# A change to a kernel

A Trainium2 kernel in Tile for eight cores. Each change is traced through the code before it is run; then its result is given, and at the end why.

## The inputs

From the reference program:

~~~python
kernel_name = 'mk_sandwich_d1_jaxref_r8_631e5f'
~~~

The reference program's inputs, by name, type and shape, before any split over the cores:

~~~text
L0_attn_x: bfloat16 [4, 512, 256]
L0_attn_Wq1: bfloat16 [256, 128]
L0_attn_Wq2: bfloat16 [128, 512]
L0_attn_Wk1: bfloat16 [256, 128]
L0_attn_Wk2: bfloat16 [128, 512]
L0_attn_Wv: bfloat16 [256, 512]
L0_attn_Wo: bfloat16 [512, 256]
L0_attn_norm_w: bfloat16 [512]
L0_ffn_W1: bfloat16 [6, 1024, 256]
L0_ffn_B1: bfloat16 [6, 1024]
L0_ffn_W2: bfloat16 [6, 256, 1024]
L0_ffn_B2: bfloat16 [6, 256]
L0_ffn_LN_G: bfloat16 [5, 256]
L0_ffn_LN_B: bfloat16 [5, 256]
~~~

## The kernel

This version passes the check below.

~~~python
import numpy as np
import concourse.bass as bass
from concourse import mybir
from concourse.masks import make_identity
AF = mybir.ActivationFunctionType
ALU = mybir.AluOpType
BF = mybir.dt.bfloat16
F32 = mybir.dt.float32
CORES = ("core_a", "core_b", "hbm")
HALO = 64
NT = HALO + 256
D = 256
NB = 6
def input_shard_spec():
    return {
        "L0_attn_x": (("core_a", "core_b"), None, None),
        "L0_ffn_W1": (None, CORES, None),
        "L0_ffn_W2": (None, None, CORES),
        "L0_ffn_B1": (None, CORES),
    }
PW = 512
SH = 0.5
def kernel(tc, ins, outs):
    nc = tc.nc
    groups = [list(range(8))]
    x = ins["L0_attn_x"]
    out = outs[0]
    mask_src = nc.inline_tensor(
        np.concatenate([np.zeros((128, 1)), np.ones((128, 1))]).astype(np.float32), name="halo_mask")
    with (
        tc.sbuf_pool(name="const", bufs=1) as cp,
        tc.sbuf_pool(name="work", bufs=2) as wp,
        tc.psum_pool(name="ps", bufs=2) as pp,
    ):
        def ph(name="h"):
            return pp.tile([128, 512], F32, tag="h", name=name, bufs=4)
        def py(name="y"):
            return pp.tile([128, 512], F32, tag="y", name=name)
        def pt(dtype=F32, name="t"):
            return pp.tile([128, 512 if dtype == F32 else 1024], dtype, tag="t", name=name)
        half = nc.sync.partition_id() % 2
        x_sb = cp.tile([128, 2, D], BF, name="x_sb")
        x_h = cp.tile([128, D], BF, name="x_h")
        mask = cp.tile([128, 1], F32, name="mask")
        w1s = cp.tile([128, NB, D], BF, name="w1s")
        w2s = cp.tile([128, 2, NB, 128], BF, name="w2s")
        wk1 = cp.tile([128, 2, 128], BF, name="wk1")
        wq1 = cp.tile([128, 2, 128], BF, name="wq1")
        wk2 = cp.tile([128, 512], BF, name="wk2")
        wq2 = cp.tile([128, 512], BF, name="wq2")
        wv = cp.tile([128, 2, 512], BF, name="wv")
        wo = cp.tile([128, 4, D], BF, name="wo")
        prm = cp.tile([32, 128], BF, name="prm")
        gbc = cp.tile([128, 5 * D], BF, name="gbc")
        brow = cp.tile([128, NB * D], BF, name="brow")
        hlf = cp.tile([128, 1], F32, name="hlf")
        warm = cp.tile([128, 1], F32, name="warm")
        nc.vector.memset(hlf[:], 0.5)
        nc.vector.memset(prm[:], 0.0)
        nc.vector.memset(brow[:].bitcast(F32), 0.0)
        nc.vector.memset(brow[64:65, 0:D], 1.0)
        lnb, lng = ins["L0_ffn_LN_B"].rearrange("(o n) d -> o (n d)", o=1), ins["L0_ffn_LN_G"].rearrange("(o n) d -> o (n d)", o=1)
        nc.gpsimd.dma_start(out=brow[0:1, :], in_=ins["L0_ffn_B2"].rearrange("(o n) d -> o (n d)", o=1))
        nc.gpsimd.dma_start(out=brow[32:33, D:], in_=lnb)
        nc.gpsimd.dma_start(out=brow[64:65, D:], in_=lng)
        nc.sync.dma_start(out=x_sb[:], in_=x[0, bass.ds(half * 256, 256), :].rearrange("(t p) d -> p t d", p=128))
        nc.sync.dma_start(out=x_h[0:HALO, :], in_=x[0, bass.ds(half * (256 - HALO), HALO), :])
        nc.sync.dma_start(out=mask[:], in_=mask_src[bass.ds(half * 128, 128), :])
        nc.scalar.dma_start(out=wk1[:], in_=ins["L0_attn_Wk1"].rearrange("(c p) m -> p c m", p=128))
        nc.scalar.dma_start(out=prm[0:6, :], in_=ins["L0_ffn_B1"][:, :])
        nc.scalar.dma_start(out=prm[6:16, :], in_=ins["L0_ffn_LN_G"].rearrange("n (r p) -> (n r) p", p=128))
        nc.scalar.dma_start(out=prm[16:20, :], in_=ins["L0_attn_norm_w"].rearrange("(r p) -> r p", p=128))
        nc.scalar.dma_start(out=wk2[:], in_=ins["L0_attn_Wk2"][:, :])
        nc.scalar.dma_start(out=wq1[:], in_=ins["L0_attn_Wq1"].rearrange("(c p) m -> p c m", p=128))
        nc.scalar.activation(warm[:], hlf[:], AF.Sigmoid)
        nc.sync.dma_start(out=wv[:], in_=ins["L0_attn_Wv"].rearrange("(c p) m -> p c m", p=128))
        nc.sync.dma_start(out=wq2[:], in_=ins["L0_attn_Wq2"][:, :])
        nc.sync.dma_start(out=w1s[:], in_=ins["L0_ffn_W1"].rearrange("n h d -> h n d"))
        nc.sync.dma_start(out=gbc[:], in_=lng.partition_broadcast(128))
        nc.sync.dma_start(out=wo[:], in_=ins["L0_attn_Wo"].rearrange("(c p) m -> p c m", p=128))
        for c in range(2):
            nc.sync.dma_start(out=w2s[:, c], in_=ins["L0_ffn_W2"][:, c * 128:(c + 1) * 128, :].rearrange("n d h -> d n h"))
        ident = cp.tile([128, 128], BF, name="ident")
        make_identity(nc, ident[:])
        nhalf = cp.tile([128, 1], F32, name="nhalf")
        nc.gpsimd.memset(nhalf[:], -0.5)
        mv3 = [cp.tile([128, 2], F32, name=f"mv3_{j}") for j in range(3)]
        bmg = cp.tile([128, NB, D], BF, name="bmg")
        rbc = cp.tile([128, NB, D], F32, name="rbc")
        selb = cp.tile([128, 128], BF, name="selb")
        nc.gpsimd.memset(selb[:], 0.0)
        nc.gpsimd.memset(selb[32:33, :], 1.0 / SH)
        nc.gpsimd.memset(selb[64:65, :], -1.0)
        ones2 = cp.tile([128, 128], BF, name="ones2")
        nc.gpsimd.memset(ones2[:], 0.0)
        nc.gpsimd.memset(ones2[0:1, :], 1.0)
        nc.gpsimd.memset(ones2[32:33, :], 1.0)
        nc.gpsimd.memset(ones2[64:65, :], -SH)
        stats = []
        for k in range(4):
            st = cp.tile([128, 9], F32, name=f"st{k}")
            nc.gpsimd.memset(st[:, 6:8], 0.0)
            nc.gpsimd.memset(st[:, 8:9], 256 * 1e-5)
            stats.append(st)
        scount = [0]
        def rpow(v):
            r = wp.tile([128, 1], F32, name="rstd", bufs=4)
            nc.gpsimd.tensor_tensor(r[:], v, nhalf[:], op=ALU.pow)
            return r
        def stats_of(src, rows=128, eps=True, mv=None):
            st = stats[scount[0] % 4]
            scount[0] += 1
            if mv is None:
                mv = wp.tile([128, 2], F32, name="mv", bufs=4)[:]
            nc.vector.bn_stats(st[0:rows, 0:6], src)
            nc.vector.bn_aggr(mv[0:rows], st[0:rows, 0:9 if eps else 6])
            return mv
        def normed(src):
            mv = stats_of(src)
            r = rpow(mv[:, 1:2])
            xc = wp.tile([128, D], BF, name="xc", bufs=3)
            nc.vector.tensor_scalar(xc[:], src, mv[:, 0:1], None, op0=ALU.subtract)
            xn = wp.tile([128, D], BF, name="xn", bufs=3)
            nc.vector.tensor_scalar(xn[:], xc[:], r[:], SH, op0=ALU.mult, op1=ALU.add)
            return xn
        def transposed(xn, rows=128):
            p = pt(BF, name="xTp")
            for c in range(2):
                nc.tensor.transpose(p[:, c * 128:c * 128 + rows], xn[0:rows, c * 128:(c + 1) * 128], ident[0:rows, 0:rows])
            return p
        pc = cp.tile([128, 32], F32, name="pc")
        b1c = cp.tile([128, 6], F32, name="b1c")
        negw = cp.tile([128, 4], F32, name="negw")
        wos = cp.tile([128, 4, D], BF, name="wos")
        def params():
            p = pt(BF, name="pT")
            nc.tensor.transpose(p[:, 0:32], prm[:], ident[0:32, 0:32])
            nc.vector.tensor_copy(pc[:], p[:, 0:32])
            nc.vector.tensor_scalar(negw[:], pc[:, 16:20], -1.0, None, op0=ALU.mult)
            nc.vector.tensor_scalar(b1c[:], pc[:, 0:6], 1.0 / (SH * 256), None, op0=ALU.mult)
        mineT = cp.tile([128, NB, PW], BF, name="mineT")
        pieces = [(i, 1) for i in range(NB)]
        every = [cp.tile([128, 8, n * PW], BF, name=f"every{i}") for i, n in pieces]
        wg = cp.tile([128, NB - 1, D], BF, name="wg")
        wn = cp.tile([128, NB, D], BF, name="wn")
        cadd = cp.tile([128, NB], F32, name="cadd")
        def spread(dst, sel, k):
            p = pt(name="spread")
            nc.tensor.matmul(p[:], sel[:], brow[:, k * 512:(k + 1) * 512], start=True, stop=True)
            nc.scalar.copy(dst[:, 2 * k:2 * k + 2, :].rearrange("p n d -> p (n d)"), p[:])
        def gain(i):
            nc.gpsimd.tensor_tensor(wg[:, i - 1, :], w1s[:, i, :], gbc[:, (i - 1) * D:i * D], op=ALU.mult)
        def rowsum(i):
            junk = wp.tile([128, D], BF, name="junkb")
            nc.vector.tensor_tensor_reduce(junk[:], w1s[:, i, :], bmg[:, i, :], op0=ALU.mult, op1=ALU.add,
                                           scale=1.0 / 256, scalar=b1c[:, i:i + 1], accum_out=cadd[:, i:i + 1])
        def shift(i):
            src = w1s[:, 0, :] if i == 0 else wg[:, i - 1, :]
            if i < 2:
                nc.vector.tensor_scalar(wn[:, i, :], src, cadd[:, i:i + 1], None, op0=ALU.add)
            else:
                nc.scalar.activation(wn[:, i, :], src, AF.Identity, bias=cadd[:, i:i + 1])
        def turn(i, cp_eng=None):
            p = pt(BF, name="wT")
            for c in range(2):
                nc.tensor.transpose(p[:, c * 128:(c + 1) * 128], wn[:, i, c * 128:(c + 1) * 128], ident[:])
            for c in range(2):
                nc.tensor.transpose(p[:, 256 + c * 128:256 + (c + 1) * 128], w2s[:, c, i, :], ident[:])
            (cp_eng or nc.scalar.copy)(mineT[:, i, :], p[:, 0:512])
        def send(cc, k):
            s, n = pieces[k]
            cc.remote_dma_broadcast_einops(
                every[k][:], mineT[:, s:s + n, :].rearrange("p n f -> p (n f)"), remote_sem=cc.sems[k],
                repeat="R p f -> S p R f")
        xnT = cp.tile([128, 2, NT], BF, name="xnT")
        k1T = cp.tile([128, NT], BF, name="k1T")
        q1T = cp.tile([128, 256], BF, name="q1T")
        def prelude():
            w = ph(name="warmup")
            for c in range(16):
                nc.tensor.matmul(w[:, 0:128], ident[:], ident[:], start=True, stop=True)
            spread(bmg, selb, 0)
            tiles = [(x_sb[:, 0], 128, HALO), (x_sb[:, 1], 128, HALO + 128), (x_h, HALO, 0)]
            r3 = [cp.tile([128, 1], F32, name=f"r3_{j}") for j in range(3)]
            def bnst(j):
                nc.vector.bn_stats(stats[j][0:tiles[j][1], 0:6], tiles[j][0][0:tiles[j][1], :])
            def bnag(j):
                rows = tiles[j][1]
                nc.vector.bn_aggr(mv3[j][0:rows], stats[j][0:rows])
                nc.gpsimd.tensor_tensor(r3[j][0:rows], mv3[j][0:rows, 1:2], nhalf[0:rows], op=ALU.pow)
            bnst(0)
            bnst(1)
            bnag(0)
            bnst(2)
            bnag(1)
            bnag(2)
            ps = []
            for j, (src, rows, col) in enumerate(tiles):
                xn = wp.tile([128, D], BF, name="xn0", bufs=3)
                if j == 2:
                    nc.vector.tensor_tensor(r3[j][0:rows], r3[j][0:rows], mask[0:rows], op=ALU.mult)
                nc.vector.tensor_scalar(xn[0:rows], src[0:rows, :], mv3[j][0:rows, 0:1], r3[j][0:rows],
                                        op0=ALU.subtract, op1=ALU.mult)
                p = transposed(xn, rows)
                nc.scalar.copy(xnT[:, :, col:col + rows], p[:, 0:256].rearrange("p (c t) -> p c t", c=2)[:, :, 0:rows])
            params()
            spread(bmg, selb, 1)
            rowsum(0)
            shift(0)
            rowsum(1)
            p = py(name="k1p")
            for c in range(2):
                nc.tensor.matmul(p[:, 0:NT], wk1[:, c], xnT[:, c, :], start=c == 0, stop=c == 1)
            nc.scalar.copy(k1T[:], p[:, 0:NT])
            p = py(name="q1p")
            for c in range(2):
                nc.tensor.matmul(p[:, 0:256], wq1[:, c], xnT[:, c, HALO:NT], start=c == 0, stop=c == 1)
            att_k(0)
            att_k(1)
            nc.vector.tensor_copy(q1T[:], p[:, 0:256])
            att_v(0)
            att_qm(0)
        oT = cp.tile([128, 4, 256], BF, name="oT")
        ac = [{} for _ in range(4)]
        def att_v(c):
            cs = slice(c * 128, (c + 1) * 128)
            ac[c]["vp"] = ph(name="vp")
            for e in range(2):
                nc.tensor.matmul(ac[c]["vp"][:, 0:NT], wv[:, e, cs], xnT[:, e, :], start=e == 0, stop=e == 1)
        def att_k(c):
            cs = slice(c * 128, (c + 1) * 128)
            t = ac[c]
            for n in ("f", "a", "kv"):
                t[n] = wp.tile([128, NT], F32, name=n)
            t["h"] = wp.tile([128, NT], BF, name="hscan")
            t["q"] = wp.tile([128, 256], BF, name="q")
            t["sq"] = wp.tile([128, 256], BF, name="sq")
            t["ql"] = wp.tile([128, 256], BF, name="ql")
            ac[c]["kp"] = ph(name="kp")
            nc.tensor.matmul(ac[c]["kp"][:, 0:NT], wk2[:, cs], k1T[:], start=True, stop=True)
        def att_qm(c):
            t = ac[c]
            cs = slice(c * 128, (c + 1) * 128)
            t["qp"] = py(name="qp")
            nc.tensor.matmul(t["qp"][:, 0:256], wq2[:, cs], q1T[:], start=True, stop=True)
        def att_f(c):
            nc.scalar.activation(ac[c]["f"][:], ac[c]["kp"][:, 0:NT], AF.Sigmoid)
        def att_a(c):
            nc.scalar.activation(ac[c]["a"][:], ac[c]["f"][:], AF.Sigmoid)
        def att_q(c):
            nc.scalar.activation(ac[c]["sq"][:], ac[c]["qp"][:, 0:256], AF.Sigmoid)
            nc.scalar.copy(ac[c]["ql"][:], ac[c]["qp"][:, 0:256])
            nc.gpsimd.tensor_tensor(ac[c]["q"][:], ac[c]["sq"][:], ac[c]["ql"][:], op=ALU.mult)
        def att_kv(c):
            nc.vector.scalar_tensor_tensor(ac[c]["kv"][:], ac[c]["a"][:], 1.0, ac[c]["vp"][:, 0:NT],
                                           op0=ALU.subtract, op1=ALU.mult)
        def att_scan(c):
            nc.vector.tensor_tensor_scan(ac[c]["h"][:], ac[c]["a"][:], ac[c]["kv"][:], 0.0, op0=ALU.mult, op1=ALU.add)
        def att_o(c):
            eng = nc.vector if c % 2 else nc.gpsimd
            eng.tensor_tensor(oT[:, c, :], ac[c]["q"][:], ac[c]["h"][:, HALO:NT], op=ALU.mult)
        def fold_wo(c):
            nc.scalar.mul(wos[:, c], wo[:, c], negw[:, c:c + 1])
        x1 = [None, None]
        xT = [None, None]
        def to_xT(j, xn):
            p = transposed(xn)
            t = wp.tile([128, 2, 128], BF, name="xT", bufs=4)
            nc.vector.tensor_copy(t[:].rearrange("p c t -> p (c t)"), p[:, 0:256])
            xT[j] = t
        ypre = [None, None]
        def residual(j, u, i):
            res = wp.tile([128, D], BF, name="res", bufs=3)
            if i == 0:
                nc.gpsimd.tensor_tensor(res[:], u[:], rbc[:, 0, :], op=ALU.add)
            else:
                t = wp.tile([128, D], F32, name="ug")
                nc.gpsimd.tensor_tensor(t[:], u[:], gbc[:, (i - 1) * D:i * D], op=ALU.mult)
                nc.gpsimd.tensor_tensor(res[:], t[:], rbc[:, i, :], op=ALU.add)
            ypre[j] = res
        def attn_mm():
            gps = [(pt(name="gram"), py(name="att")) for _ in range(2)]
            for cs in ((0, 1, 2), (3,)):
                for j, (g, p) in enumerate(gps):
                    js = slice(j * 128, (j + 1) * 128)
                    for c in cs:
                        nc.tensor.matmul(p[:, 0:256], oT[:, c, js], wos[:, c], start=c == 0, stop=c == 3)
                    for c in cs:
                        nc.tensor.matmul(g[:, 0:128], oT[:, c, js], oT[:, c, js], start=c == 0, stop=c == 3)
            return gps
        def attn_out(gps):
            mvs, rs, zs, xcs, xns = [], [], [], [], []
            for g, p in gps:
                mv = wp.tile([128, 2], F32, name="mv", bufs=4)
                nc.vector.bn_stats(stats[2][:, 0:6], p[:, 0:256])
                junk = wp.tile([128, 128], F32, name="junk")
                ms = wp.tile([128, 1], F32, name="ms")
                nc.vector.tensor_tensor_reduce(junk[:], g[:, 0:128], ident[:], op0=ALU.mult, op1=ALU.add,
                                               scale=1.0, scalar=512e-6, accum_out=ms[:])
                nc.vector.bn_aggr(mv[:], stats[2][:, 0:6])
                v2 = wp.tile([128, 1], F32, name="v2")
                nc.vector.scalar_tensor_tensor(v2[:], ms[:], 1e-5 / 512, mv[:, 1:2], op0=ALU.mult, op1=ALU.add)
                rs.append(rpow(v2[:]))
                mvs.append(mv)
            def zsub(j):
                zt = wp.tile([128, D], F32, name="z")
                nc.vector.tensor_scalar(zt[:], gps[j][1][:, 0:256], mvs[j][:, 0:1], None, op0=ALU.subtract)
                zs.append(zt)
            def resid(j):
                x1[j] = cp.tile([128, D], F32, name=f"x1_{j}")
                nc.vector.scalar_tensor_tensor(x1[j][:], zs[j][:], rs[j][:], x_sb[:, j], op0=ALU.mult, op1=ALU.add)
            def bnst(j):
                mvs[j] = wp.tile([128, 2], F32, name="mv", bufs=4)
                nc.vector.bn_stats(stats[j][:, 0:6], x1[j][:])
            def bnag(j):
                nc.vector.bn_aggr(mvs[j][:], stats[j][:])
                rs[j] = rpow(mvs[j][:, 1:2])
            def cent(j):
                xc = wp.tile([128, D], BF, name="xc", bufs=3)
                nc.vector.tensor_scalar(xc[:], x1[j][:], mvs[j][:, 0:1], None, op0=ALU.subtract)
                xcs.append(xc)
            def scal(j):
                xn = wp.tile([128, D], BF, name="xn", bufs=3)
                nc.vector.tensor_scalar(xn[:], xcs[j][:], rs[j][:], SH, op0=ALU.mult, op1=ALU.add)
                xns.append(xn)
            zsub(0)
            resid(0)
            zsub(1)
            bnst(0)
            resid(1)
            bnag(0)
            bnst(1)
            cent(0)
            bnag(1)
            scal(0)
            cent(1)
            scal(1)
            to_xT(0, xns[0])
            to_xT(1, xns[1])
            residual(0, xns[0], 0)
            residual(1, xns[1], 0)
            scount[0] = 2
        o_mine = cp.tile([128, 2, D], BF, name="o_mine")
        o_all = [cp.tile([128, 8, D], BF, name=f"o_all{j}") for j in range(2)]
        def final(j, y):
            mv = stats_of(y[:, 0:256])
            r = rpow(mv[:, 1:2])
            z = wp.tile([128, D], F32, name="z")
            nc.vector.tensor_scalar(z[:], y[:, 0:256], mv[:, 0:1], None, op0=ALU.subtract)
            nc.vector.scalar_tensor_tensor(o_mine[:, j], z[:], r[:], x1[j][:], op0=ALU.mult, op1=ALU.add)
        warm2 = cp.tile([128, 1], F32, name="warm2")
        E = mybir.EngineType
        ENG = {E.PE, E.Activation, E.DVE, E.Pool}
        with tc.collective(replica_groups=groups, shared_outs=[e[:] for e in every], sems=NB) as cc:
            with tc.manual_schedule(engines=ENG):
                prelude()
                gain(1)
                att_f(0)
                att_f(1)
                att_a(0)
                att_a(1)
                att_q(0)
                att_v(1)
                att_qm(1)
                att_kv(0)
                att_scan(0)
                shift(1)
                att_o(0)
                att_kv(1)
                att_scan(1)
                att_q(1)
                att_o(1)
                att_k(2)
                att_f(2)
                att_k(3)
                att_f(3)
                att_v(2)
                att_qm(2)
                att_a(2)
                att_a(3)
                att_v(3)
                att_qm(3)
                att_q(2)
                att_q(3)
                att_kv(2)
                att_scan(2)
                att_kv(3)
                att_o(2)
                att_scan(3)
                att_o(3)
                turn(0)
                send(cc, 0)
                for c in range(4):
                    fold_wo(c)
                turn(1)
                send(cc, 1)
                gain(2)
                gain(3)
                spread(bmg, selb, 2)
                nc.scalar.activation(warm2[:], hlf[:], AF.Gelu)
                rowsum(2)
                hot = ph(name="hot")
                for c in range(12):
                    nc.tensor.matmul(hot[:, 0:128], ident[:], ident[:], start=True, stop=True)
                gps = attn_mm()
                for k in range(3):
                    spread(rbc, ones2, k)
                hot = ph(name="hot")
                for c in range(50):
                    nc.tensor.matmul(hot[:, 0:128], ident[:], ident[:], start=True, stop=True)
                attn_out(gps)
                pend = None
                shift(2)
                gain(4)
                gain(5)
                for i in range(3, NB):
                    rowsum(i)
                    shift(i)
                for s in range(2 * NB):
                    i, j = s // 2, s % 2
                    if j == 0:
                        cc.wait_inc(cc.sems[i], 16, acquire=[every[i][:]])
                    w = every[i]
                    t = xT[j]
                    hT = wp.tile([128, 8, 128], BF, name="hT")
                    for b in range(2):
                        hp = ph(name="hp")
                        for r in range(4):
                            for c in range(2):
                                nc.tensor.matmul(hp[:, r * 128:(r + 1) * 128], w[:, b * 4 + r, c * 128:(c + 1) * 128], t[:, c],
                                                 start=c == 0, stop=c == 1)
                        for r in range(0, 4, 2):
                            nc.scalar.activation(hT[:, b * 4 + r:b * 4 + r + 2].rearrange("p r t -> p (r t)"),
                                                 hp[:, r * 128:(r + 2) * 128], AF.Gelu)
                    y = py(name="yf")
                    nc.tensor.matmul(y[:, 0:256], ident[:], ypre[j][:], start=True, stop=False)
                    for r in range(8):
                        nc.tensor.matmul(y[:, 0:256], hT[:, r], w[:, r, 256:512], start=False, stop=r == 7)
                        if r == 2 and pend is not None:
                            to_xT(1 - j, pend)
                            pend = None
                        if r == 4 and s == 0:
                            turn(2)
                    if s in (1, 2, 3):
                        turn(2 + s)
                    if i < NB - 1:
                        pend = normed(y[:, 0:256])
                        residual(j, pend, i + 1)
                    else:
                        final(j, y)
                    if s in (0, 2, 3, 4):
                        send(cc, {0: 2, 2: 3, 3: 4, 4: 5}[s])
        with tc.collective(replica_groups=groups, shared_outs=[o[:] for o in o_all], sems=2) as cc:
            for j in range(2):
                cc.remote_dma_broadcast_einops(o_all[j][:], o_mine[:, j], remote_sem=cc.sems[j], repeat="R p f -> S p R f")
            for j in range(2):
                cc.wait_inc(cc.sems[j], 16, acquire=[o_all[j][:]])
        ov = out.rearrange("b (h t p) d -> t p (b h) d", t=2, p=128)
        for j in range(2):
            nc.sync.dma_start(out=ov[j], in_=o_all[j][:])
~~~

## The check

Each version is built for the chip and then run in the instruction-level simulator with its race detector on. The run must end, and the outputs must be finite and agree with the reference within bounds. A version can fail by a data race, a semaphore race, a deadlock, NaN or inf, wrong values, a read of memory that it has not written, or a refusal by the build. The simulator fills memory that was never written with NaN and refuses most reads of bytes that still belong to an earlier tile. Tile gives a tile its slot at its first write; tiles of one tag take their slots in the order in which the code first writes them, while other ready work may be reordered; a deadlock over slots is found when the kernel is built.

## Change 1, to the kernel above

~~~diff
--- before.py
+++ after.py
@@ -86,21 +86,22 @@
         nc.gpsimd.memset(nhalf[:], -0.5)
         mv3 = [cp.tile([128, 2], F32, name=f"mv3_{j}") for j in range(3)]
         bmg = cp.tile([128, NB, D], BF, name="bmg")
+        nc.vector.memset(bmg[:, 0, :], -1.0)
         rbc = cp.tile([128, NB, D], F32, name="rbc")
         selb = cp.tile([128, 128], BF, name="selb")
-        nc.gpsimd.memset(selb[:], 0.0)
-        nc.gpsimd.memset(selb[32:33, :], 1.0 / SH)
-        nc.gpsimd.memset(selb[64:65, :], -1.0)
+        nc.vector.memset(selb[:], 0.0)
+        nc.vector.memset(selb[32:33, :], 1.0 / SH)
+        nc.vector.memset(selb[64:65, :], -1.0)
         ones2 = cp.tile([128, 128], BF, name="ones2")
-        nc.gpsimd.memset(ones2[:], 0.0)
-        nc.gpsimd.memset(ones2[0:1, :], 1.0)
-        nc.gpsimd.memset(ones2[32:33, :], 1.0)
-        nc.gpsimd.memset(ones2[64:65, :], -SH)
+        nc.vector.memset(ones2[:], 0.0)
+        nc.vector.memset(ones2[0:1, :], 1.0)
+        nc.vector.memset(ones2[32:33, :], 1.0)
+        nc.vector.memset(ones2[64:65, :], -SH)
         stats = []
         for k in range(4):
             st = cp.tile([128, 9], F32, name=f"st{k}")
-            nc.gpsimd.memset(st[:, 6:8], 0.0)
-            nc.gpsimd.memset(st[:, 8:9], 256 * 1e-5)
+            nc.vector.memset(st[:, 6:8], 0.0)
+            nc.vector.memset(st[:, 8:9], 256 * 1e-5)
             stats.append(st)
         scount = [0]
         def rpow(v):
@@ -144,10 +145,10 @@
         wg = cp.tile([128, NB - 1, D], BF, name="wg")
         wn = cp.tile([128, NB, D], BF, name="wn")
         cadd = cp.tile([128, NB], F32, name="cadd")
-        def spread(dst, sel, k):
+        def spread(dst, sel, lo, n):
             p = pt(name="spread")
-            nc.tensor.matmul(p[:], sel[:], brow[:, k * 512:(k + 1) * 512], start=True, stop=True)
-            nc.scalar.copy(dst[:, 2 * k:2 * k + 2, :].rearrange("p n d -> p (n d)"), p[:])
+            nc.tensor.matmul(p[:, 0:n * D], sel[:], brow[:, lo * D:(lo + n) * D], start=True, stop=True)
+            nc.scalar.copy(dst[:, lo:lo + n, :].rearrange("p n d -> p (n d)"), p[:, 0:n * D])
         def gain(i):
             nc.gpsimd.tensor_tensor(wg[:, i - 1, :], w1s[:, i, :], gbc[:, (i - 1) * D:i * D], op=ALU.mult)
         def rowsum(i):
@@ -179,7 +180,6 @@
             w = ph(name="warmup")
             for c in range(16):
                 nc.tensor.matmul(w[:, 0:128], ident[:], ident[:], start=True, stop=True)
-            spread(bmg, selb, 0)
             tiles = [(x_sb[:, 0], 128, HALO), (x_sb[:, 1], 128, HALO + 128), (x_h, HALO, 0)]
             r3 = [cp.tile([128, 1], F32, name=f"r3_{j}") for j in range(3)]
             def bnst(j):
@@ -204,7 +204,7 @@
                 p = transposed(xn, rows)
                 nc.scalar.copy(xnT[:, :, col:col + rows], p[:, 0:256].rearrange("p (c t) -> p c t", c=2)[:, :, 0:rows])
             params()
-            spread(bmg, selb, 1)
+            spread(bmg, selb, 1, 1)
             rowsum(0)
             shift(0)
             rowsum(1)
@@ -231,11 +231,11 @@
             cs = slice(c * 128, (c + 1) * 128)
             t = ac[c]
             for n in ("f", "a", "kv"):
-                t[n] = wp.tile([128, NT], F32, name=n)
-            t["h"] = wp.tile([128, NT], BF, name="hscan")
-            t["q"] = wp.tile([128, 256], BF, name="q")
-            t["sq"] = wp.tile([128, 256], BF, name="sq")
-            t["ql"] = wp.tile([128, 256], BF, name="ql")
+                t[n] = wp.tile([128, NT], F32, name=n, bufs=4)
+            t["h"] = wp.tile([128, NT], BF, name="hscan", bufs=4)
+            t["q"] = wp.tile([128, 256], BF, name="q", bufs=4)
+            t["sq"] = wp.tile([128, 256], BF, name="sq", bufs=4)
+            t["ql"] = wp.tile([128, 256], BF, name="ql", bufs=4)
             ac[c]["kp"] = ph(name="kp")
             nc.tensor.matmul(ac[c]["kp"][:, 0:NT], wk2[:, cs], k1T[:], start=True, stop=True)
         def att_qm(c):
@@ -257,7 +257,7 @@
         def att_scan(c):
             nc.vector.tensor_tensor_scan(ac[c]["h"][:], ac[c]["a"][:], ac[c]["kv"][:], 0.0, op0=ALU.mult, op1=ALU.add)
         def att_o(c):
-            eng = nc.vector if c % 2 else nc.gpsimd
+            eng = nc.vector if c else nc.gpsimd
             eng.tensor_tensor(oT[:, c, :], ac[c]["q"][:], ac[c]["h"][:, HALO:NT], op=ALU.mult)
         def fold_wo(c):
             nc.scalar.mul(wos[:, c], wo[:, c], negw[:, c:c + 1])
@@ -288,58 +288,62 @@
                     for c in cs:
                         nc.tensor.matmul(g[:, 0:128], oT[:, c, js], oT[:, c, js], start=c == 0, stop=c == 3)
             return gps
+        xm = cp.tile([128, 2, D], F32, name="xm")
+        def center_x():
+            for j in range(2):
+                nc.vector.tensor_scalar(xm[:, j], x_sb[:, j], mv3[j][:, 0:1], None, op0=ALU.subtract)
+        zs, r1 = [None, None], [None, None]
         def attn_out(gps):
-            mvs, rs, zs, xcs, xns = [], [], [], [], []
-            for g, p in gps:
-                mv = wp.tile([128, 2], F32, name="mv", bufs=4)
-                nc.vector.bn_stats(stats[2][:, 0:6], p[:, 0:256])
+            T = [{} for _ in gps]
+            def small(j, name):
+                T[j][name] = wp.tile([128, 1], F32, name=name)
+                return T[j][name][:]
+            def bnst(j):
+                T[j]["mv"] = wp.tile([128, 2], F32, name="mv", bufs=4)
+                nc.vector.bn_stats(stats[2 + j][:, 0:6], gps[j][1][:, 0:256])
+            def square(j):
                 junk = wp.tile([128, 128], F32, name="junk")
-                ms = wp.tile([128, 1], F32, name="ms")
-                nc.vector.tensor_tensor_reduce(junk[:], g[:, 0:128], ident[:], op0=ALU.mult, op1=ALU.add,
-                                               scale=1.0, scalar=512e-6, accum_out=ms[:])
-                nc.vector.bn_aggr(mv[:], stats[2][:, 0:6])
-                v2 = wp.tile([128, 1], F32, name="v2")
-                nc.vector.scalar_tensor_tensor(v2[:], ms[:], 1e-5 / 512, mv[:, 1:2], op0=ALU.mult, op1=ALU.add)
-                rs.append(rpow(v2[:]))
-                mvs.append(mv)
+                nc.vector.tensor_tensor_reduce(junk[:], gps[j][0][:, 0:128], ident[:], op0=ALU.mult, op1=ALU.add,
+                                               scale=1.0, scalar=512e-6, accum_out=small(j, "ms"))
+            def bnag(j):
+                nc.vector.bn_aggr(T[j]["mv"][:], stats[2 + j][:, 0:6])
+            def vz(j):
+                nc.vector.scalar_tensor_tensor(small(j, "v2"), T[j]["ms"][:], 1e-5 / 512, T[j]["mv"][:, 1:2],
+                                               op0=ALU.mult, op1=ALU.add)
+                r1[j] = cp.tile([128, 1], F32, name=f"r1_{j}")
+                nc.gpsimd.tensor_tensor(r1[j][:], T[j]["v2"][:], nhalf[:], op=ALU.pow)
             def zsub(j):
-                zt = wp.tile([128, D], F32, name="z")
-                nc.vector.tensor_scalar(zt[:], gps[j][1][:, 0:256], mvs[j][:, 0:1], None, op0=ALU.subtract)
-                zs.append(zt)
-            def resid(j):
-                x1[j] = cp.tile([128, D], F32, name=f"x1_{j}")
-                nc.vector.scalar_tensor_tensor(x1[j][:], zs[j][:], rs[j][:], x_sb[:, j], op0=ALU.mult, op1=ALU.add)
-            def bnst(j):
-                mvs[j] = wp.tile([128, 2], F32, name="mv", bufs=4)
-                nc.vector.bn_stats(stats[j][:, 0:6], x1[j][:])
-            def bnag(j):
-                nc.vector.bn_aggr(mvs[j][:], stats[j][:])
-                rs[j] = rpow(mvs[j][:, 1:2])
+                nc.vector.tensor_scalar(small(j, "nm"), T[j]["mv"][:, 0:1], -1.0, None, op0=ALU.mult)
+                zs[j] = cp.tile([128, D], F32, name=f"z1_{j}")
+                nc.scalar.activation(zs[j][:], gps[j][1][:, 0:256], AF.Identity, bias=T[j]["nm"][:])
+            def cov(j):
+                junk = wp.tile([128, D], F32, name="junkc")
+                nc.vector.tensor_tensor_reduce(junk[:], xm[:, j], gps[j][1][:, 0:256], op0=ALU.mult, op1=ALU.add,
+                                               scale=2.0 / 256, scalar=0.0, accum_out=small(j, "c2"))
+            def var_a(j):
+                nc.vector.tensor_scalar(small(j, "va"), T[j]["mv"][:, 1:2], r1[j][:], T[j]["c2"][:], op0=ALU.mult, op1=ALU.add)
+            def var_b(j):
+                nc.vector.tensor_scalar(small(j, "vb"), T[j]["va"][:], r1[j][:], mv3[j][:, 1:2], op0=ALU.mult, op1=ALU.add)
+                T[j]["r2"] = rpow(T[j]["vb"][:])
             def cent(j):
-                xc = wp.tile([128, D], BF, name="xc", bufs=3)
-                nc.vector.tensor_scalar(xc[:], x1[j][:], mvs[j][:, 0:1], None, op0=ALU.subtract)
-                xcs.append(xc)
+                T[j]["xc"] = wp.tile([128, D], BF, name="xc", bufs=3)
+                nc.vector.scalar_tensor_tensor(T[j]["xc"][:], zs[j][:], r1[j][:], xm[:, j], op0=ALU.mult, op1=ALU.add)
             def scal(j):
-                xn = wp.tile([128, D], BF, name="xn", bufs=3)
-                nc.vector.tensor_scalar(xn[:], xcs[j][:], rs[j][:], SH, op0=ALU.mult, op1=ALU.add)
-                xns.append(xn)
-            zsub(0)
-            resid(0)
-            zsub(1)
-            bnst(0)
-            resid(1)
-            bnag(0)
-            bnst(1)
-            cent(0)
-            bnag(1)
-            scal(0)
-            cent(1)
+                T[j]["xn"] = wp.tile([128, D], BF, name="xn", bufs=3)
+                nc.vector.tensor_scalar(T[j]["xn"][:], T[j]["xc"][:], T[j]["r2"][:], SH, op0=ALU.mult, op1=ALU.add)
+            for f, j in ((bnst, 0), (square, 0), (bnag, 0), (vz, 0), (zsub, 0), (cov, 0), (bnst, 1), (square, 1),
+                         (var_a, 0), (bnag, 1), (var_b, 0), (vz, 1), (zsub, 1), (cov, 1), (cent, 0), (var_a, 1),
+                         (scal, 0), (var_b, 1), (cent, 1)):
+                f(j)
+            to_xT(0, T[0]["xn"])
+            residual(0, T[0]["xn"], 0)
             scal(1)
-            to_xT(0, xns[0])
-            to_xT(1, xns[1])
-            residual(0, xns[0], 0)
-            residual(1, xns[1], 0)
-            scount[0] = 2
+            to_xT(1, T[1]["xn"])
+            residual(1, T[1]["xn"], 0)
+            scount[0] = 0
+        def resid(j):
+            x1[j] = cp.tile([128, D], F32, name=f"x1_{j}")
+            nc.vector.scalar_tensor_tensor(x1[j][:], zs[j][:], r1[j][:], x_sb[:, j], op0=ALU.mult, op1=ALU.add)
         o_mine = cp.tile([128, 2, D], BF, name="o_mine")
         o_all = [cp.tile([128, 8, D], BF, name=f"o_all{j}") for j in range(2)]
         def final(j, y):
@@ -366,56 +370,52 @@
                 att_scan(0)
                 shift(1)
                 att_o(0)
-                att_kv(1)
-                att_scan(1)
-                att_q(1)
-                att_o(1)
                 att_k(2)
                 att_f(2)
                 att_k(3)
                 att_f(3)
+                att_kv(1)
+                att_scan(1)
+                att_a(2)
                 att_v(2)
                 att_qm(2)
-                att_a(2)
                 att_a(3)
                 att_v(3)
+                att_q(1)
+                att_o(1)
                 att_qm(3)
                 att_q(2)
                 att_q(3)
                 att_kv(2)
                 att_scan(2)
+                for c in range(4):
+                    fold_wo(c)
                 att_kv(3)
                 att_o(2)
                 att_scan(3)
                 att_o(3)
                 turn(0)
                 send(cc, 0)
-                for c in range(4):
-                    fold_wo(c)
-                turn(1)
-                send(cc, 1)
                 gain(2)
                 gain(3)
-                spread(bmg, selb, 2)
                 nc.scalar.activation(warm2[:], hlf[:], AF.Gelu)
-                rowsum(2)
+                center_x()
+                spread(rbc, ones2, 0, 2)
                 hot = ph(name="hot")
                 for c in range(12):
                     nc.tensor.matmul(hot[:, 0:128], ident[:], ident[:], start=True, stop=True)
                 gps = attn_mm()
-                for k in range(3):
-                    spread(rbc, ones2, k)
                 hot = ph(name="hot")
-                for c in range(50):
+                for c in range(28):
                     nc.tensor.matmul(hot[:, 0:128], ident[:], ident[:], start=True, stop=True)
                 attn_out(gps)
-                pend = None
-                shift(2)
+                turn(1)
+                send(cc, 1)
                 gain(4)
                 gain(5)
-                for i in range(3, NB):
-                    rowsum(i)
-                    shift(i)
+                spread(bmg, selb, 2, 2)
+                spread(bmg, selb, 4, 2)
+                pend = None
                 for s in range(2 * NB):
                     i, j = s // 2, s % 2
                     if j == 0:
@@ -436,20 +436,26 @@
                     nc.tensor.matmul(y[:, 0:256], ident[:], ypre[j][:], start=True, stop=False)
                     for r in range(8):
                         nc.tensor.matmul(y[:, 0:256], hT[:, r], w[:, r, 256:512], start=False, stop=r == 7)
-                        if r == 2 and pend is not None:
+                        if r == 4 and pend is not None:
                             to_xT(1 - j, pend)
                             pend = None
-                        if r == 4 and s == 0:
-                            turn(2)
-                    if s in (1, 2, 3):
+                    if s < 4:
+                        rowsum(2 + s)
+                        shift(2 + s)
                         turn(2 + s)
+                    if s == 0:
+                        spread(rbc, ones2, 2, 2)
+                    if s == 4:
+                        spread(rbc, ones2, 4, 2)
+                    if s in (5, 6):
+                        resid(s - 5)
                     if i < NB - 1:
                         pend = normed(y[:, 0:256])
                         residual(j, pend, i + 1)
                     else:
                         final(j, y)
-                    if s in (0, 2, 3, 4):
-                        send(cc, {0: 2, 2: 3, 3: 4, 4: 5}[s])
+                    if s < 4:
+                        send(cc, 2 + s)
         with tc.collective(replica_groups=groups, shared_outs=[o[:] for o in o_all], sems=2) as cc:
             for j in range(2):
                 cc.remote_dma_broadcast_einops(o_all[j][:], o_mine[:, j], remote_sem=cc.sems[j], repeat="R p f -> S p R f")
~~~

### Trace

1. Hunks, in order.
 - Setup: `bmg[:, 0, :]` set to -1.0; memsets of `selb`, `ones2` and `st{k}` move from gpsimd to vector.
 - `spread(dst, sel, lo, n)` covers n blocks of D columns.
 - Prelude: `spread(bmg, selb, 0)` removed; the second becomes `(1, 1)`.
 - `att_k`: tags f, a, kv, hscan, q, sq, ql get four slots. `att_o`: chunk 2 moves to vector.
 - New `xm`, `center_x`; `attn_out` rewritten with `z1_j`, `r1_j` and small tiles; `resid` leaves `attn_out`.
 - Attention order changed; `fold_wo` earlier; `turn(1)`/`send(cc, 1)` later; `spread` calls for bmg and rbc moved.
 - Loop: rowsum/shift/turn/send of 2..5 at s = 0..3, rbc spreads at s = 0 and 4, `resid` at s = 5 and 6, `to_xT` at r == 4.

2. Who writes `bmg`? Old block 0 was `selb` against `brow[:, 0:256]`: row 32 there is 0, row 64 is 1.0 with weight -1.0, and row 0 has weight 0. The result is -1, which is the memset. Block 1 is `(1, 1)`, columns 256:512, before `rowsum(1)`. Blocks 2-3 and 4-5 are spread before the loop, ahead of `rowsum(2)` at s = 0. All six are written before being read.

3. Who writes `rbc`? `(0, 2)` precedes `attn_mm`; `residual(0, ..., 0)` reads block 0, and s = 0, 1 read block 1. s = 2, 3 read block 2 and s = 4, 5 read block 3, both from the spread at s = 0. s = 6..9 read 4 and 5, from s = 4. Every read has its producer earlier in the code. An n = 2 spread is 512 fp32, exactly one bank; n = 1 is half.

4. The memsets start at partitions 0, 32 and 64, and vector can write SBUF. `st` columns 6:9 are set before any `bn_aggr`. `selb` and `ones2` are complete before the first spread. Nothing is left unwritten.

5. Algebra. `mv3[j]` comes from aggregating nine columns, so column 1 is var(x) plus 1e-5; only the r3 tile for j = 2 is masked, and `mv3` is never overwritten. `xm = x - mean(x)`. `cov` gives (2/256)·sum(xm·att) = 2cov, since xm sums to zero and the mean of att drops out. `va = var·r1 + 2cov`; `vb = va·r1 + var(x) + eps`. This is var(z·r1 + x) + eps. `bnag` takes `stats[2 + j][:, 0:6]`, so var(att) carries no eps, as before. `cent` forms z·r1 + xm, which is x1 minus its mean. The old normalisation is reproduced; rounding moves slightly and all of it is fp32 until xc.

6. Are the new operands legal? `var_a` and `var_b` use two [128,1] fp32 scalars, one dtype. `cov` has one PSUM input (`gps[j][1]`) and SBUF `xm`; the Trainium skill's PSUM page allows VectorE at most one tensor input from PSUM. `zsub` is an Identity activation with an fp32 bias pointer, the form `shift` uses. `accum_out` is fp32. In `vz`, `small(j, "v2")` is evaluated first, but `T[j]["ms"]` was set in `square(j)` and `T[j]["mv"]` in `bnst(j)`. In the tuple list var_a(0) follows vz(0) and cov(0); cent(1) follows vz(1) and zsub(1). No key is missing.

7. Can ACT `zsub(j)` and DVE `cov(j)` collide? Both read one att bank, and the PSUM page counts read against read as a collision on the same bank and quadrant. They access one tile, and Tile serialises any same-bank pair of two engines within a tensor. So cov(0) waits for zsub(0), which needs only `nm` and earlier ACT work. That closes both the collision and a cycle between the two queues.

8. Slots of tag h (four). warmup, kp0, kp1, vp0 fill them. vp1 reuses warmup's. kp2 and kp3 can take those freed by att_f(0) and att_f(1), both earlier. vp2 can take vp0's, freed by att_kv(0), earlier. vp3 can take one of vp1's (att_kv(1)), kp2's (att_f(2)) or kp3's (att_f(3)), all before it. The two `hot` tiles are written only by PE and release.

9. Slots of tag y (two). k1p, q1p, qp0, qp1, qp2, qp3, att0, att1, then yf. qp2 needs att_q(0), which is earlier. qp3 needs qp1 freed by att_q(1), and the diff puts `att_q(1)` before `att_qm(3)`. ACT reaches att_q(1) after att_a(3), whose kp3 is issued on PE before qp3. DVE's att_o(1) waits for Pool's product, which needs only att_q(1). att0 and att1 wait for att_q(2), att_q(3). yf at s = 0 needs cov(0) and zsub(0), earlier in both queues. No loop.

10. Slots of tag t (two). turn(0) and the rbc spread are emptied by ACT copies; gram0 and gram1 then occupy both. The xTp of `to_xT(0)` needs `square(0)`, that of `to_xT(1)` needs `square(1)`, and both squares precede `cent(0)` on DVE. turn(1) and the bmg spreads follow the xT copies. In the loop each tile is drained by a copy coded before the next request but one.

11. Loop order. s = 0: wait sems[0]; matmuls and Gelu; rowsum(2) on DVE; shift(2) on ACT using wg from gain(2); turn(2); send 2. s = 1, 2, 3 send 3, 4, 5. Waits: sems[1] at s = 2 (sent before the loop), sems[2] at s = 4, sems[5] at s = 10. Each core therefore sends each piece ahead of its own wait for it, and each piece keeps its own semaphore. gain(4), gain(5) precede shift(4) at s = 2. turn comes after the y group ends, in another bank.

12. `to_xT(1 - j, pend)` at r == 4: s = 1 writes xT[0], read at s = 2; the last, at s = 10, handles the tile from s = 9 and writes xT[1], read at s = 11. `pend` at s = 10 is cleared and `final` sets none.

13. `resid(0)` at s = 5 and `resid(1)` at s = 6 write x1 before `final` at s = 10, 11. Their `z1_j` and `r1_j` are single-use const tiles, so later `z` or `rstd` rotations do not touch them. `scount[0] = 0` merely restarts the stats rotation; Tile orders reuse.

14. Space: roughly 12 KiB for the extra att slots, 4 KiB for xm and z1, 2 KiB for junkc. The largest items, six `every` tiles of 8192 bytes and two `o_all` of 4096, make 56 KiB; with the rest the total stays far below 208 KiB.

15. Weighing: no fault was found. The riskiest new access is the shared reading of the att banks by ACT and DVE, closed by same-tensor bank serialisation; next is qp3's slot, closed by `att_q(1)` standing ahead of `att_qm(3)`. The remaining exposure is an unseen builder rule. The forecast is that the version passes.

Verdict before the run: it passes the check (chance of passing: 88 in 100).

### Result

The version passed the check.

## Why change 1 passed

A near version read memory that it had not written, or went out of bounds:

~~~text
concourse.bass_interp.WorkerFailure: Worker process crashed during simulation: 3 (exit code 1), 4 (exit code 1), 5 (exit code 1), 6 (exit code 1), 7 (exit code 1), 8 (exit code 1)
Worker 3 raised RuntimeError: Attempt to read data for sbuf tensor rbc_157 (id: 28) accessed memory that's uninitialized
(The other workers' errors are in this exception's `raised`, and on stderr.)
~~~

From that version to this one:

~~~diff
--- before.py
+++ after.py
@@ -401,4 +401,5 @@
                 nc.scalar.activation(warm2[:], hlf[:], AF.Gelu)
                 center_x()
+                spread(rbc, ones2, 0, 2)
                 hot = ph(name="hot")
                 for c in range(12):
@@ -413,5 +414,4 @@
                 gain(4)
                 gain(5)
-                spread(rbc, ones2, 0, 2)
                 spread(bmg, selb, 2, 2)
                 spread(bmg, selb, 4, 2)
~~~

The near version breaks at `rbc`. The rewritten `attn_out` calls `residual(0, T[0]["xn"], 0)` and `residual(1, T[1]["xn"], 0)`, and each has Pool add `rbc[:, 0, :]`. That block's only writer is `spread(rbc, ones2, 0, 2)`, which this version codes after `center_x()`, ahead of `attn_mm()` and `attn_out(gps)`. Tile therefore sees a write followed by a read and makes Pool wait for the ScalarE copy.

The near version lacks that line there and has it after `gain(5)`, behind `attn_out(gps)`. Its only writer of block 0 is then coded after both reads, so no dependency can make the reads wait for it. The run stopped with `rbc_157` read while uninitialized. The message does not name the reading instruction; the first `residual` call is the likely one.

The rule has two parts: the check refuses most reads of unwritten memory, this read of `rbc` among them, and Tile's dependencies follow the order in which the code makes accesses.

The later blocks hold too. Block 1 comes from the same spread. Blocks 2 and 3 come from the spread at s = 0 and are first read at s = 2 and s = 4; blocks 4 and 5 come from the spread at s = 4 and are first read at s = 6 and s = 8.

On a chip. No chip run of this version is shown, and a pass in the simulator leaves that open.

The trace in hindsight. Step 3 decided it: it lists the writer of every `rbc` block before its reader, which is exactly what the near version lacks for block 0. Step 15 names other accesses as the riskiest, but the reasons for the pass stand. Step 14 is false in "The largest items, six `every` tiles of 8192 bytes and two `o_all` of 4096": `rbc` (6 x 256 x 4) and `mineT` (6 x 512 x 2) take 6144 bytes each per partition, more than an `o_all`. Its 56 KiB sum for the listed tiles is right. The pass settles the doubt over an unseen builder rule and the slot orders in steps 8 to 10 for this build; step 14's space total was left as an estimate.

To carry over. When a precompute such as `spread` is moved past a function that hides reads of its output, list each block's first reader inside that function and confirm that the block's writer is coded before the call.
